# A change to a kernel

A Trainium2 kernel in raw Bass. Each change is traced through the code before it is run; then its result is given, and at the end why.

## The inputs

From the reference program:

~~~python
kernel_name = 'mk_adj_resnorm_d4_adj_r2_2a14a9'
~~~

The reference program's inputs, by name, type and shape:

~~~text
x: float32 [16, 512, 64]
adj: float32 [16, 512, 512]
nodemask: bool [16, 512]
L0_gnn_W1: float32 [64, 128]
L0_gnn_b1: float32 [128]
L0_gnn_W2: float32 [128, 64]
L0_gnn_b2: float32 [64]
L1_gnn_kernel: float32 [64, 64]
L2_gnn_gamma: float32 [64]
L2_gnn_beta: float32 [64]
L2_gnn_W: float32 [64, 64]
L2_gnn_b: float32 [64]
L3_gnn_W1: float32 [64, 64]
L3_gnn_b1: float32 [64]
L3_gnn_W2: float32 [64, 64]
L3_gnn_b2: float32 [64]
L3_gnn_W_ih: float32 [192, 64]
L3_gnn_b_ih: float32 [192]
L3_gnn_W_hh: float32 [192, 64]
L3_gnn_b_hh: float32 [192]
~~~

## The kernel

This version passes the check below. Parts that the changes do not touch are left out, as marked.

~~~python
# ... lines 1 to 4 stand in the diff
ACT = mybir.ActivationFunctionType
DT = mybir.dt
F32, F16, BF16, U16, I16, I32, U8 = DT.float32, DT.float16, DT.bfloat16, DT.uint16, DT.int16, DT.int32, DT.uint8
B, N, C, H = 16, 512, 64, 128
P = 128
NT = N // P
PAIRS = B // 2
G = 16
SPAN = N // G
WORD = 16
NH = N // WORD
K = 6
TRIM, KEEP = 10, 2
QW = (0.25, 0.5, 0.25)
EPS = 1e-5
SLOTS = 4
CW = 8
GROUPS = C // 8
STEEP = 64.0
TAUS = 3
FIRST, TAG = 0x7F80, 0x7C
DEEP = 6
HOT = 3
LEAD = (0, 4, 9, 14, 22)
SUM_AT = (4, 5, 6, 4)
LATE = LEAD[NT]
STEP = [LATE + n for n in (0, 1, 2, 4, 6, 7, 9, 11, 13, 14, 15, 17, 19, 21)]
# ... lines 32 to 34 left out
ROW_GROUP = (1, 1, 3, 3, 0, 0, 2, 2)
# ... lines 36 to 56 left out
def sides(t, p, r, d):
    m = sum(1 for i in range(r, N, 2 * p) if i + p + d <= N)
    low = t[:, :, 0:2 * p * m].rearrange("q a (m t w) -> q a m t w", t=2, w=p)[:, :, :, r // p, :]
    if r:
        high = t[:, :, r + d:r + d + 2 * p * m].rearrange("q a (m t w) -> q a m t w", t=2, w=p)[:, :, :, 0, :]
    else:
        high = t[:, :, 0:2 * p * m].rearrange("q a (m t w) -> q a m t w", t=2, w=p)[:, :, :, 1, :]
# ... lines 64 to 89 left out
def build(nc, x_in, adj_in, mask_in, w0a, b0a, w0b, b0b, k1, gamma, beta, w2, b2,
          w3a, b3a, w3b, b3b, w_ih, b_ih, w_hh, b_hh, out):
    ctx = ExitStack()
    with ctx:
# ... lines 94 to 101 left out
        x_all = sb("x_all", [P, NT, B, C], F32)
# ... lines 103 to 106 left out
        rowsum = sb("rowsum", [P, B, NT], F32)
        mask_t = sb("mask_t", [P, NT, B], F32)
# ... lines 109 to 116 left out
        rank_t = sb("rank_t", [P, NT, B, C], F16)
# ... lines 118 to 128 left out
        with ExitStack() as bank_ctx:
            ring_pair = bank_ctx.enter_context(nc.psum_tensor("ring", [P, 2, 512], F32))
            bcast = bank_ctx.enter_context(nc.psum_tensor("bcast", [P, 3, 512], F32))
# ... lines 132 to 134 left out
        nb_sum = nv_sum = ring[1][:, 0:NT]
        dense_bank = bcast[:, 2, :]
# ... lines 137 to 139 left out
        with sort_ctx:
# ... lines 141 to 144 left out
            steps, size = [], 0
# ... lines 146 to 172 left out
        upper, sel_a, sel_f, one_u, eq_bias = (views[n] for n in ("upper", "sel_a", "sel_f", "one_u", "eq_bias"))
        group_id, first_tag = (views[n].rearrange("p (g c) -> p g c", c=C) for n in ("group_id", "first_tag"))
# ... lines 175 to 179 left out
        change, first = late[:, 0:3, :], late[:, 3, :].bitcast(BF16)
# ... lines 181 to 186 left out
        small = sb("small", [P, 16, NT], F32)
        small_u = sb("small_u", [P, 4, NT], U16)
        mult3 = sb("mult3", [P, NT, 3], U16)
        low3 = sb("low3", [P, NT, 3], U16)
        frac3 = sb("frac3", [P, NT, 3], U16)
        limit = sb("limit", [P, NT, TAUS], F32)
        above = sb("above", [P, NT, TAUS], F32)
        weight = sb("weight", [P, 2, NT, 3, 2], F32)
        member = sb("member", [P, NT, 4, G * C], BF16)
        rank_u = sb("rank_u", [P, 3, NT, C], U16)
        group_of = sb("group_of", [P, NT, C], F16)
        shares = sb("shares", [P, 3, NT, C], BF16)
        cnt2 = sb("cnt2", [P, 2, G * C], F16)
        words = sb("words", [P, 3, G * C], U16)
        own = words[:, 0, :].bitcast(BF16).rearrange("p (g c) -> p g c", g=G)
# ... lines 202 to 218 left out
        agg = sb("agg", [P, NT, C], F32)
        sum_t = sb("sum_t", [P, N], F32)
        feat_t = sum_t[0:C, :]
        pre = sb("pre", [P, NT, C], F32)
        scaled = sb("scaled", [P, NT, C], F32)
        split3 = sb("split3", [P, 3, NT, C], BF16)
        stats = sb("stats", [P, NT, 6], F32)
        moments = sb("moments", [P, NT, 2], F32)
        inv = sb("inv", [P, 2, NT], F32)
# ... lines 228 to 238 left out
        rest = slots("rest", [P, NT, C], F32)
# ... lines 240 to 262 left out
        S = {n: sem(n) for n in names}
# ... lines 264 to 267 left out
        nb, en, f1, f2, s1, s2 = (small[:, n, :] for n in range(6))
        def xb(b):
            return x_all[:, :, b, :]
# ... lines 271 to 275 left out
        def _(sp):
            for t in range(0, NT, 2):
                sp.dma_start(x_all[:, t], x_in.rearrange("b (t p) c -> t p b c", p=P)[t]).then_inc(S["x_loaded"], 16)
# ... lines 279 to 295 left out
            sp.wait_ge(S["xT_ev"], PAIRS)
# ... lines 297 to 300 left out
            for h in range(2):
                for g8 in range(GROUPS):
                    for i in range(2):
                        to, at = sum_rows(g8) + 16 * i + 4 * (g8 % 4), C * h + 32 * i + 4 * g8
                        sp.dma_start(unspan[to:to + 4, :, h], span_of[at:at + 4, :]).then_inc(S["unspan_in"], 16)
# ... lines 306 to 314 left out
            def fine_part(g8, n, s, lo, hi):
                slots_of = fine_rows[:, :, :].rearrange("p (q s e) n -> p q s e n", s=2, e=2)
                row, to = s * C + 8 * g8, 32 * ROW_GROUP[g8] + 8 * n
# ... lines 318 to 373 left out
            for t in range(NT):
                sp.wait_ge(S["tile_done"], t + 1)
                sp.dma_start(out.rearrange("b (t p) c -> t p b c", p=P)[t], x_all[:, t]).then_inc(S["out_done"], 16)
            sp.wait_ge(S["out_done"], 64)
        @block.gpsimd
        def _(g):
            n = [0]
            def made(ins):
# ... lines 382 to 416 left out
            g.wait_ge(S["rankT_ev"], PAIRS)
# ... lines 418 to 422 left out
        def _(pe):
# ... lines 424 to 436 left out
            pe.wait_ge(S["xT_ev"], PAIRS)
            pe.wait_ge(S["consts_in"], 16)
            pe.wait_ge(S["cdone"], 3)
            def turn_ranks():
                pe.wait_ge(S["rank_ready"], 1)
                for a in range(PAIRS):
                    if a == 1:
                        pe.wait_ge(S["nv_read"], 1)
# ... lines 445 to 460 left out
            def units(l, n):
                while l is not None and issued[0] < n:
                    u = issued[0]
                    if u + 2 < UNITS:
                        spread(l, u + 2)
                    away(l, u)
                    lookup(l, u)
                    if u % 4 == 1 and u >= 5:
                        total(l, u // 4 - 1)
                    issued[0] += 1
# ... lines 471 to 509 left out
            def spread(l, u):
                k, g8 = unit(u)
                at = P * (g8 % 4)
                to, behind = spread_bank(l, u)
# ... lines 514 to 544 left out
            def total(l, m):
# ... lines 546 to 548 left out
                for u in range(4 * m, 4 * m + 4):
                    g8 = unit(u)[1]
                    to = sum_rows(g8)
# ... lines 552 to 617 left out
            def select(b, l):
# ... lines 619 to 640 left out
                pe.wait_ge(S["cw_ev"], NT * CW * b + NT * CW)
            def region(t, p, l, d):
# ... lines 643 to 684 left out
                if p is not None:
                    pe.wait_ge(S["member_ready"], NT * p + NT)
                    chunk(p, 0, 0)
                    pe.wait_ge(S["nv_read"], p + 1)
# ... lines 689 to 793 left out
        def _(act):
            run = nc.scalar.activation
            for t in range(1, NT, 2):
                act.dma_start(x_all[:, t], x_in.rearrange("b (t p) c -> t p b c", p=P)[t]).then_inc(S["x_loaded"], 16)
# ... lines 798 to 803 left out
            run(mask_t[:, :, :].rearrange(flat), bcast[:, 0, 0:NT * B], ACT.Copy).then_inc(S["mask_ready"], 1)
# ... lines 805 to 807 left out
            stays = 0
            for n, (p, r, d, m, at) in enumerate(steps):
                if r:
                    act.wait_ge(S["step_done"], n)
                    wait(act, S["stay_done"], stays)
# ... lines 813 to 816 left out
            def convert_one(b, i):
                run(adj_b[:, i, :], adj_f[:, i, :], ACT.Copy, accum_out=rowsum[:, b, i:i + 1]).then_inc(S["adjb_ready"], 1)
# ... lines 819 to 826 left out
            def keep_turned(b, lo, hi):
                if lo == 0:
                    act.wait_ge(S["cw_ps"], NT * CW * b)
                for j in range(lo, hi):
                    keep_one(b, j)
            def apart_from(b, i):
                if i == 0:
                    act.wait_ge(S["middle_ready"], b + 1)
                act.wait_ge(S["cnt_ps"], NT * b + i + 1)
                wait(act, S["drop_ready"], NT * b + i - 1)
                run(apart_of[:, i % 2, :], ring[i % 2][:, :], ACT.Abs, bias=s1[:, i:i + 1]).then_inc(S["apart_ready"], 1)
# ... lines 838 to 840 left out
            def replay():
                act.wait_ge(S["step_done"], len(steps))
                for e, (p, r, d, m, at) in enumerate(reversed(steps)):
                    if e >= 2:
                        act.wait_ge(S["swap_used"], e - 1)
                    run(swap[:, e % 2, 0:PAIRS * m * p], swapped[:, at:at + PAIRS * m * p], ACT.Copy).then_inc(S["swap_ready"], 1)
                    if e == twos:
                        act.wait_ge(S["twos_done"], 1)
                        run(perm[:, PAIRS // 2:, :].rearrange("q a (k t) -> q a t k", t=2), perm_2[:, PAIRS // 2:], ACT.Copy).then_inc(S["perm_made"], 1)
# ... lines 850 to 862 left out
                for a in range(PAIRS):
                    act.wait_ge(S["rankT_ps"], a + 1)
                    run(rank_t[:, :, 2 * a:2 * a + 2, :].rearrange("p t b c -> p t (b c)"),
                        ring[a % 2][:, :].bitcast(F16)[:, 0:N].rearrange("p (t q) -> p t q", t=NT), ACT.Copy).then_inc(S["rankT_ev"], 1)
            def chunk(b, i, n):
# ... lines 868 to 873 left out
                act.wait_ge(S["cw_ps"], NT * CW * b + u + 1)
# ... lines 875 to 877 left out
            def keep_sums(b, i):
                act.wait_ge(S["sums_ps"], 2 * (NT * b + i) + 2)
                run(result[:, 3, i, :, :].rearrange(flat).bitcast(BF16), first_sum, ACT.Copy).then_inc(S["sums_ev"], 1)
                run(result[:, 0, i, :, :].rearrange(flat), size_sum, ACT.Copy).then_inc(S["sums_ev"], 1)
            spread_to = [0]
            def units(l, n):
                while l is not None and spread_to[0] < min(n, UNITS + 2):
                    u = spread_to[0]
                    if u < UNITS:
                        spread(l, u)
                    if u >= 2 and not by_vector(l):
                        evict(l, u - 2)
                    spread_to[0] += 1
# ... lines 891 to 900 left out
            def hidden(d):
                act.wait_ge(S["h_ps"], d + 1)
                run(hid_t[:, :], dense_bank, ACT.Relu, bias=b0a_s[:, :]).then_inc(S["h_ev"], 1)
            def root_of(d, n):
                act.wait_ge(S["z_ready"], 3 * d + n + 1)
                run(inv[:, n % 2, :], small[:, 13 if n == 1 else 14, :], ACT.Sqrt).then_inc(S["sd_ready"], 1)
            def feature(d):
                act.wait_ge(S["x1T_ps"], d + 1)
                run(feat_t[:, :], dense_bank[0:C, :], ACT.Copy).then_inc(S["x1T_ev"], 1)
# ... lines 910 to 944 left out
            def region(t, p, l, d):
# ... lines 946 to 1022 left out
            run(root[:, :, :], rowsum[:, :, :], ACT.Sqrt).then_inc(S["roots2"], 1)
# ... lines 1024 to 1056 left out
        def _(dve):
            v = nc.vector
            tt, ts, stt = v.tensor_tensor, v.tensor_scalar, v.scalar_tensor_tensor
            count = [0]
            def did(ins):
                ins.then_inc(S["dve_chain"], 1)
                count[0] += 1
                return count[0]
            def need(n):
                if n > 0:
# ... lines 1067 to 1072 stand in the diff
                count[0] = 0
            def tell(name):
                need(count[0])
                v.engine_nop().then_inc(S[name], 1)
            dve.wait_ge(S["cdone"], 2)
            m31, m15, of16, own_p, own_32, less_16, less_8, is_16 = (at_f[:, n:n + 1] for n in range(8))
            did(ts(at_i[:, 1:2], at_i[:, 0:1], 15, None, ALU.bitwise_and))
            did(ts(at_i[:, 2:3], at_i[:, 0:1], 4, 3, ALU.logical_shift_right, ALU.bitwise_and))
            did(ts(at_i[:, 4:5], at_i[:, 0:1], 6, 4, ALU.logical_shift_right, ALU.logical_shift_left))
            did(ts(at_i[:, 3:4], at_i[:, 0:1], 31, None, ALU.bitwise_and))
            did(v.tensor_copy(own_p, at_i[:, 0:1]))
            need(count[0])
# ... lines 1085 to 1108 left out
            dve.wait_ge(S["xT_ev"], PAIRS)
            def apart(t, m, p):
                return t.rearrange("q (a m w) -> q a m w", a=PAIRS, w=p)
            stays = 0
            for n, (p, r, d, m, at) in enumerate(steps):
                lo, hi, _ = sides(keys[n % 2], p, r, d)
                new_lo, new_hi, _ = sides(keys[1 - n % 2], p, r, d)
                wait(dve, S["step_done"], n)
                wait(dve, S["stay_done"], stays)
# ... lines 1118 to 1124 left out
            dve.wait_ge(S["stay_done"], stays)
            ordered = keys[len(steps) % 2]
            dve.wait_ge(S["stage_out"], 16)
            dve.wait_ge(S["perm_made"], PAIRS)
# ... lines 1129 to 1143 left out
            def replay():
                for e, (p, r, d, m, at) in enumerate(reversed(steps)):
                    if e == twos:
                        tell("twos_done")
                        did(v.tensor_copy(perm[:, 0:PAIRS // 2, :].rearrange("q a (k t) -> q a t k", t=2), perm_2[:, 0:PAIRS // 2]))
                        dve.wait_ge(S["perm_made"], PAIRS + 1)
                    if p == 1:
                        plo = perm_2[:, :, r, 0:m].unsqueeze(3)
                        phi = (perm_2[:, :, 0, (d + 1) // 2:(d + 1) // 2 + m] if r else perm_2[:, :, 1, 0:m]).unsqueeze(3)
                    else:
                        plo, phi, _ = sides(perm, p, r, d)
                    de, sw = apart(delta[:, 0:PAIRS * m * p], m, p), apart(swap[:, e % 2, 0:PAIRS * m * p], m, p)
                    need(count[0])
                    then(tt(de, phi, plo, ALU.subtract))
                    dve.wait_ge(S["swap_ready"], e + 1)
                    tt(de, de, sw, ALU.mult).then_inc(S["swap_used"], 1)
                    dve.wait_ge(S["swap_used"], e + 1)
                    did(tt(plo, plo, de, ALU.add))
                    did(tt(phi, phi, de, ALU.subtract))
                    if e == 21:
                        dve.wait_ge(S["consts_in"], 16)
                        dve.wait_ge(S["cdone"], 3)
# ... lines 1166 to 1172 stand in the diff
                    if e in (29, 30):
# ... lines 1174 to 1207 stand in the diff
                for j in range(NT):
                    own_block = neigh_t[:, j, P * j:P * j + P]
                    did(tt(own_block, own_block, identb[:, :], ALU.is_gt))
# ... lines 1211 to 1227 stand in the diff
            def keep(b, j):
                dve.wait_ge(S["kept_made"], NT * b + j + 1)
                tt(kept_t[:, j, P * j:P * j + P], kept_t[:, j, P * j:P * j + P], identb[:, :], ALU.add).then_inc(S["kept_ready"], 1)
# ... lines 1231 to 1248 stand in the diff
                    dve.wait_ge(S["found_ps"], UNITS * l + u - DEEP + 1)
                ts(prod[:, u % DEEP, :], rows[u % 2][:, :], 0.0, None, ALU.max).then_inc(S["prod_by_dve"], 1)
            evicted = [0]
            def units(l, n):
                while l is not None and evicted[0] < n:
                    if by_vector(l):
                        evict(l, evicted[0])
                    evicted[0] += 1
            def select(b, i, l):
                cnt = cnt2[:, i % 2]
                last, starts = (G - 1) * C, picked[:, 3].bitcast(BF16)
                def pick(w):
                    did(tt(picked[:, w], below[:, :], change[:, w, :].unsqueeze(1).to_broadcast([P, TAUS, G * C]), ALU.mult))
                dve.wait_ge(S["cw_ev"], NT * CW * b + CW * i + 2)
# ... lines 1263 to 1266 left out
                for k in range(TAUS):
                    did(ts(below[:, k, 0:last], cnt[:, 0:last], limit[:, i, k:k + 1], None, ALU.is_le))
                dve.wait_ge(S["cw_ev"], NT * CW * b + CW * i + 6)
                need(count[0])
                did(tt(change[:, 1:3, 0:last], words[:, 1:3, 0:last], words[:, 1:3, C:], ALU.bitwise_xor))
                did(v.tensor_copy(change[:, 1:3, last:], words[:, 1:3, 0:C]))
                dve.wait_ge(S["cw_ev"], NT * CW * b + CW * i + CW)
                then(ts(first[:, :].bitcast(U16), first[:, :].bitcast(U16), FIRST, None, ALU.bitwise_and))
                tt(first_at[:, 0:last], first[:, C:], first_tag[:, 1:, :].rearrange(flat), ALU.mult).then_inc(S["tile_read"], 1)
                dve.wait_ge(S["tile_read"], NT * b + i + 1)
                need(count[0])
                tt(starts[:, :, 0:last], starts[:, :, 0:last], first_at[:, 0:last].unsqueeze(1).to_broadcast([P, TAUS, last]), ALU.mult).then_inc(S["first_picked"], 1)
                then(ts(sizes, cnt[:, 0:last], 1024.0, None, ALU.add))
                did(tt(sizes[:, C:], sizes[:, C:], cnt[:, 0:last - C], ALU.subtract))
                need(count[0])
                v.engine_nop().then_inc(S["cnt_read"], 1)
                units(l, LEAD[i + 1])
                need(count[0])
                wait(dve, S["sums_ps"], 2 * (NT * b + i))
                tt(picked[:, 0].bitcast(F16)[:, :, 0:last], below[:, :, 0:last], sizes.unsqueeze(1).to_broadcast([P, TAUS, last]), ALU.mult).then_inc(S["size_picked"], 1)
                pick(1)
                tt(picked[:, 2], below[:, :, :], change[:, 2, :].unsqueeze(1).to_broadcast([P, TAUS, G * C]), ALU.mult).then_inc(S["mask_used"], 1)
                need(count[0])
                dve.wait_ge(S["mask_used"], NT * b + i + 1)
                a = picked[:, 1:3].rearrange("p w k n -> p (w k) n")
                n = G * C // 2
                while n > C:
                    then(tt(a[:, :, 0:n], a[:, :, 0:n], a[:, :, n:2 * n], ALU.bitwise_xor))
                    n //= 2
                did(tt(result[:, 1:3, i, :, :], picked[:, 1:3, :, 0:C], picked[:, 1:3, :, C:2 * C], ALU.bitwise_xor))
# ... lines 1297 to 1301 left out
            def rows_of(t):
                return t.rearrange(q3, c=C)
            def sixteens(t):
                return t.rearrange("p (q b e) -> p q b e", b=4, e=16)
            def fours(t):
                return t.rearrange("p (q h a e) -> p h q a e", h=2, e=4, a=GROUPS)
            def coarse(s):
# ... lines 1309 to 1534 stand in the diff
            tell("l1_done")
            for b in range(B):
                dve.wait_ge(S["bT_ps"], b + 1)
                v.bn_stats(bn_stat[:, b, :], bank[b % 2][0:C, 0, :]).then_inc(S["bn_read"], 1)
            dve.wait_ge(S["bn_read"], B)
            then(v.bn_aggr(bn_mom[:, :], bn_stat[:, :, :].rearrange(flat)))
            then(ts(bn_s[:, 0:1], bn_mom[:, 1:2], EPS, None, ALU.add))
            tell("bn_var")
            dve.wait_ge(S["bn_dev"], 1)
            then(v.reciprocal(bn_s[:, 1:2], bn_s[:, 1:2]))
            then(tt(bn_s[:, 2:3], bn_s[:, 1:2], gamma_s[:, :], ALU.mult))
            then(tt(bn_s[:, 3:4], bn_s[:, 2:3], bn_mom[:, 0:1], ALU.mult))
            then(tt(bn_s[:, 3:4], beta_s[:, :], bn_s[:, 3:4], ALU.subtract))
# ... lines 1548 to 1555 left out
            v.engine_nop().then_inc(S["graph_done"], SLOTS)
            restart()
            def cut3(q, name):
# ... lines 1559 to 1561 left out
                tt(cut[q][:, 2], rest[q][:, :, :], cut[q][:, 1], ALU.subtract).then_inc(S[name], 1)
# ... lines 1563 to 1573 left out
            def stage(new, old, done):
                for q, b, g in new:
                    v.tensor_copy(cur[q][:, :, :], x_all[:, :, b, :]).then_inc(S["cur_ready"], 1)
# ... lines 1577 to 1589 left out
                for q, b, g in new:
# ... lines 1591 to 1597 left out
                    ts(dev[q][:, 0, :], mom[q][:, :, 1], EPS, None, ALU.add).then_inc(S["var_ready"], 1)
# ... lines 1599 to 1627 left out
            v.engine_nop().then_inc(S["last_var"], 1)
# ... lines 1629 to 1657 left out
~~~

## The check

Each version is built for the chip and then run in the instruction-level simulator with its race detector on. The run must end, and the outputs must be finite and agree with the reference within bounds. A version can fail by a data race, a semaphore race, a deadlock, NaN or inf, wrong values, a read of memory that it has not written, or a refusal by the build. The simulator fills memory that was never written with NaN and refuses most reads of bytes that still belong to an earlier tile.

## Change 1, to the kernel above

~~~diff
--- before.py
+++ after.py
@@ -1,4 +1,5 @@
 from contextlib import ExitStack
+from itertools import chain
 import concourse.bass as bass
 from concourse import mybir
 ALU = mybir.AluOpType
@@ -1067,6 +1068,17 @@
                     dve.wait_ge(S["dve_chain"], n)
             def then(ins):
                 need(did(ins))
+            def beside(ins, other):
+                n = did(ins)
+                next(other, None)
+                need(n)
+            def alone(other):
+                for _ in other:
+                    pass
+            def pause(n):
+                for _ in range(n):
+                    yield
+            nothing = iter(())
             def restart():
                 need(count[0])
                 dve.sem_clear(S["dve_chain"])
@@ -1166,7 +1178,7 @@
                         dve.wait_ge(S["mask_ready"], 2)
                         clear_own(0)
                     if e == 22:
-                        middles(0)
+                        alone(middles(0))
                     if e in (25, 27):
                         drop(0, e - 25)
                         drop(0, e - 24)
@@ -1174,34 +1186,52 @@
                         keep(0, 2 * (e - 29))
                         keep(0, 2 * (e - 29) + 1)
                     if e == 33:
-                        limits(0)
+                        alone(limits(0))
                 tell("rank_ready")
                 restart()
             def rank_bits(b):
-                then(v.tensor_copy(rank_u[:, 0], rank_t[:, :, b, :]))
-                did(ts(rank_u[:, 1], rank_u[:, 0], SPAN - 1, None, ALU.bitwise_and))
-                then(ts(rank_u[:, 2], rank_u[:, 0], 5, None, ALU.logical_shift_right))
-                did(v.tensor_copy(group_of[:, :, :], rank_u[:, 2]))
+                if b:
+                    dve.wait_ge(S["cw_ps"], NT * CW * b)
+                dve.wait_ge(S["rankT_ev"], PAIRS if b else 1)
+                whole = did(v.tensor_copy(rank_u[:, 0], rank_t[:, :, b, :]))
+                yield
+                need(whole)
+                inside = did(ts(rank_u[:, 1], rank_u[:, 0], SPAN - 1, None, ALU.bitwise_and))
+                yield
+                group = did(ts(rank_u[:, 2], rank_u[:, 0], 5, None, ALU.logical_shift_right))
+                yield
+                bit_at = did(ts(rank_u[:, 0], rank_u[:, 0], WORD - 1, None, ALU.bitwise_and))
+                yield
+                need(inside)
                 did(ts(shares[:, 2].bitcast(U16), rank_u[:, 1], -256.0, 16384.0, ALU.mult, ALU.add))
-                did(ts(rank_u[:, 0], rank_u[:, 0], WORD - 1, None, ALU.bitwise_and))
-                then(ts(rank_u[:, 1], rank_u[:, 1], 4, None, ALU.logical_shift_right))
-                then(tt(rank_u[:, 2], one_u[:, :].unsqueeze(1).to_broadcast([P, NT, C]), rank_u[:, 0], ALU.logical_shift_left))
-                then(tt(shares[:, 1], rank_u[:, 2], rank_u[:, 1], ALU.mult))
-                then(tt(shares[:, 0], rank_u[:, 2], shares[:, 1], ALU.subtract))
+                yield
+                need(group)
+                group = did(v.tensor_copy(group_of[:, :, :], rank_u[:, 2]))
+                yield
+                word = did(ts(rank_u[:, 1], rank_u[:, 1], 4, None, ALU.logical_shift_right))
+                yield
+                need(max(bit_at, group))
+                bit_at = did(tt(rank_u[:, 2], one_u[:, :].unsqueeze(1).to_broadcast([P, NT, C]), rank_u[:, 0], ALU.logical_shift_left))
+                yield
+                need(max(word, bit_at))
+                high = did(tt(shares[:, 1], rank_u[:, 2], rank_u[:, 1], ALU.mult))
+                yield
+                need(high)
+                did(tt(shares[:, 0], rank_u[:, 2], shares[:, 1], ALU.subtract))
+                yield
             def members(b, j):
-                if j == 0:
-                    if b:
-                        dve.wait_ge(S["cw_ps"], NT * CW * b)
-                    dve.wait_ge(S["rankT_ev"], PAIRS if b else 1)
-                    rank_bits(b)
                 spread_g = group_of[:, j].unsqueeze(1).to_broadcast([P, G, C])
                 if j:
                     dve.wait_ge(S["member_ready"], NT * b + j)
-                did(tt(own[:, :, :], spread_g, group_id[:, :, :], ALU.is_equal))
+                need(count[0] - 1)
+                made = did(tt(own[:, :, :], spread_g, group_id[:, :, :], ALU.is_equal))
+                yield
                 did(tt(member[:, j, 0, :].rearrange("p (g c) -> p g c", g=G), spread_g, group_id[:, :, :], ALU.is_le))
-                need(count[0] - 1)
+                yield
+                need(made)
                 tt(member[:, j, 1:4, :].rearrange("p s (g c) -> p s g c", g=G), own[:, :, :].unsqueeze(1).to_broadcast([P, 3, G, C]),
                    shares[:, :, j, :].unsqueeze(2).to_broadcast([P, 3, G, C]), ALU.mult).then_inc(S["member_ready"], 1)
+                yield
             def clear_own(b):
                 dve.wait_ge(S["adjT_ev"], NT * b + NT)
                 dve.wait_ge(S["adj_out"], 16 * b + 16)
@@ -1211,17 +1241,33 @@
                 tell("neighT_ready")
             def middles(b):
                 dve.wait_ge(S["nb_ps"], b + 1)
-                did(ts(en, nb_sum, float(TRIM), None, ALU.is_gt))
-                then(ts(small_u[:, 0, :], nb_sum, 1.0, None, ALU.add))
-                tell("nb_read")
-                did(tt(en, en, mask_t[:, :, b], ALU.mult))
-                then(ts(small_u[:, 1, :], small_u[:, 0, :], 1, None, ALU.logical_shift_right))
-                did(ts(f1, small_u[:, 1, :], 1.5, 1.0, ALU.mult, ALU.add))
-                then(ts(f2, small_u[:, 1, :], 0.5, None, ALU.mult))
-                did(tt(f1, f1, en, ALU.mult))
-                then(tt(s2, f2, en, ALU.mult))
-                then(ts(s1, f1, -1.0, 1.0, ALU.mult, ALU.add))
-                tell("middle_ready")
+                many = did(ts(en, nb_sum, float(TRIM), None, ALU.is_gt))
+                yield
+                step = did(ts(small_u[:, 0, :], nb_sum, 1.0, None, ALU.add))
+                yield
+                need(step)
+                v.engine_nop().then_inc(S["nb_read"], 1)
+                need(many)
+                many = did(tt(en, en, mask_t[:, :, b], ALU.mult))
+                yield
+                step = did(ts(small_u[:, 1, :], small_u[:, 0, :], 1, None, ALU.logical_shift_right))
+                yield
+                need(step)
+                first_mark = did(ts(f1, small_u[:, 1, :], 1.5, 1.0, ALU.mult, ALU.add))
+                yield
+                second_mark = did(ts(f2, small_u[:, 1, :], 0.5, None, ALU.mult))
+                yield
+                need(max(many, first_mark))
+                first_mark = did(tt(f1, f1, en, ALU.mult))
+                yield
+                need(second_mark)
+                second_mark = did(tt(s2, f2, en, ALU.mult))
+                yield
+                need(first_mark)
+                first_mark = did(ts(s1, f1, -1.0, 1.0, ALU.mult, ALU.add))
+                yield
+                need(max(first_mark, second_mark))
+                v.engine_nop().then_inc(S["middle_ready"], 1)
             def drop(b, i):
                 dve.wait_ge(S["apart_ready"], NT * b + i + 1)
                 stt(out=drop1[:, i, :], in0=apart_of[:, i % 2, :], scalar=s2[:, i:i + 1], in1=adj_b[:, i, :], op0=ALU.is_equal, op1=ALU.mult).then_inc(S["drop_ready"], 1)
@@ -1231,18 +1277,28 @@
             def limits(b):
                 dve.wait_ge(S["nv_ps"], b + 1)
                 for t in range(3):
-                    did(ts(mult3[:, :, t], nv_sum, float(t + 1), -float(t + 1), ALU.mult, ALU.add))
-                tell("nv_read")
-                did(ts(low3[:, :, :], mult3[:, :, :], 2, None, ALU.logical_shift_right))
-                then(ts(frac3[:, :, :], mult3[:, :, :], 3, None, ALU.bitwise_and))
+                    last = did(ts(mult3[:, :, t], nv_sum, float(t + 1), -float(t + 1), ALU.mult, ALU.add))
+                    yield
+                need(last)
+                v.engine_nop().then_inc(S["nv_read"], 1)
+                low = did(ts(low3[:, :, :], mult3[:, :, :], 2, None, ALU.logical_shift_right))
+                yield
+                rest = did(ts(frac3[:, :, :], mult3[:, :, :], 3, None, ALU.bitwise_and))
+                yield
+                need(low)
                 did(ts(limit[:, :, :], low3[:, :, :], 0.0, None, ALU.add))
-                then(ts(above[:, :, :], low3[:, :, :], 1.0, None, ALU.add))
+                yield
+                did(ts(above[:, :, :], low3[:, :, :], 1.0, None, ALU.add))
+                yield
+                need(rest)
+                upper = [0] * 3
                 for t in range(3):
-                    did(ts(weight[:, b % 2, :, t, 1], frac3[:, :, t], QW[t] / 4, None, ALU.mult))
-                need(count[0])
+                    upper[t] = did(ts(weight[:, b % 2, :, t, 1], frac3[:, :, t], QW[t] / 4, None, ALU.mult))
+                    yield
                 for t in range(3):
+                    need(upper[t])
                     did(ts(weight[:, b % 2, :, t, 0], weight[:, b % 2, :, t, 1], -1.0, QW[t], ALU.mult, ALU.add))
-                need(count[0])
+                    yield
             def evict(l, u):
                 dve.wait_ge(S["row_ps"], UNITS * l + u + 1)
                 if u >= DEEP:
@@ -1309,226 +1365,256 @@
                 return idx[:, :, :, :, 0, :].rearrange("p t (q s) b e -> p t q s b e", s=2)[:, :, :, s].rearrange("p t q b e -> p (t q) b e")
             def fine(s):
                 return idx_b[:, :, :].rearrange("p t (q s a h e) -> p t q s a h e", s=2, h=2, e=4, a=GROUPS)[:, :, :, s].rearrange("p t q a h e -> p h (t q) a e")
-            def pop(word, x2, x4, x8, t):
-                then(ts(t, word, 1, 0x5555, ALU.logical_shift_right, ALU.bitwise_and))
-                then(tt(x2, word, t, ALU.subtract))
+            def pop(word, x2, x4, x8, t, other):
+                beside(ts(t, word, 1, 0x5555, ALU.logical_shift_right, ALU.bitwise_and), other)
+                beside(tt(x2, word, t, ALU.subtract), other)
                 did(ts(t, x2, 2, 0x3333, ALU.logical_shift_right, ALU.bitwise_and))
-                then(ts(x4, x2, 0x3333, None, ALU.bitwise_and))
-                then(tt(x4, x4, t, ALU.add))
-                then(ts(t, x4, 4, None, ALU.logical_shift_right))
-                then(tt(t, t, x4, ALU.add))
-                then(ts(x8, t, 0x0F0F, None, ALU.bitwise_and))
+                beside(ts(x4, x2, 0x3333, None, ALU.bitwise_and), other)
+                beside(tt(x4, x4, t, ALU.add), other)
+                beside(ts(t, x4, 4, None, ALU.logical_shift_right), other)
+                beside(tt(t, t, x4, ALU.add), other)
+                beside(ts(x8, t, 0x0F0F, None, ALU.bitwise_and), other)
             cx, wl, wh, nf = r3(0), r3(1), r3(2), r3(3)
             x2, x4, x8, t, r, bit, sh, upper_half, a_of = tmp
             blk, mixed, step = x2, sh, x4
             rest_of, pos, none_left, base, next_at, nf_tag = cx, wh, bit, sh, x4, x8
-            def bits_start(t_of):
+            def bits_start(t_of, other):
                 if t_of:
                     dve.wait_ge(S["idxT_ps"], TURNS * t_of)
-                then(ts(t, cx, 1023, None, ALU.bitwise_and))
+                beside(ts(t, cx, 1023, None, ALU.bitwise_and), other)
                 lim = limit[:, :, :].rearrange("p i t -> p (i t)").unsqueeze(2).to_broadcast([P, NT * TAUS, C])
-                then(tt(rows_of(r), lim, rows_of(t), ALU.subtract))
-            def bits_first(l):
-                pop(wl, x2, x4, x8, t)
-                did(ts(t, x8, 8, None, ALU.logical_shift_right))
-                need(count[0])
-                then(tt(t, t, x8, ALU.add))
-                then(ts(t, t, 31, None, ALU.bitwise_and))
-                then(tt(bit, r, t, ALU.is_ge))
+                beside(tt(rows_of(r), lim, rows_of(t), ALU.subtract), other)
+            def bits_first(other):
+                pop(wl, x2, x4, x8, t, other)
                 did(ts(blk, cx, 10, 1, ALU.logical_shift_right, ALU.logical_shift_left))
-                then(tt(t, t, bit, ALU.mult))
+                beside(ts(t, x8, 8, None, ALU.logical_shift_right), other)
+                beside(tt(t, t, x8, ALU.add), other)
                 did(tt(mixed, wl, wh, ALU.bitwise_xor))
-                units(l, STEP[3])
-                did(ts(step, bit, 0.0, None, ALU.is_equal))
-                then(tt(r, r, t, ALU.subtract))
-                then(ts(t.bitcast(I16), bit, -1.0, None, ALU.mult))
-                did(tt(a_of, blk, bit, ALU.add))
+                beside(ts(t, t, 31, None, ALU.bitwise_and), other)
+                beside(tt(bit, r, t, ALU.is_ge), other)
+                beside(tt(t, t, bit, ALU.mult), other)
+                stays = did(ts(step, bit, 0.0, None, ALU.is_equal))
+                beside(tt(r, r, t, ALU.subtract), other)
+                flags = did(ts(t.bitcast(I16), bit, -1.0, None, ALU.mult))
+                a_made = did(tt(a_of, blk, bit, ALU.add))
+                need(stays)
                 did(tt(upper_half, wh, step, ALU.mult))
-                then(tt(t, t, mixed, ALU.bitwise_and))
-                then(tt(wl, wl, t, ALU.bitwise_xor))
+                need(flags)
+                beside(tt(t, t, mixed, ALU.bitwise_and), other)
+                need(a_made)
                 did(ts(coarse(0), sixteens(a_of), -16.0, None, ALU.add))
-            def bits_second():
-                then(ts(t, x8, 255, None, ALU.bitwise_and))
-                then(tt(bit, r, t, ALU.is_ge))
-                did(tt(t, t, bit, ALU.mult))
-                then(ts(sh, bit, 3, None, ALU.logical_shift_left))
-                then(tt(r, r, t, ALU.subtract))
-            def narrow(field, size):
-                then(tt(t, field, sh, ALU.logical_shift_right))
-                then(ts(t, t, 2 ** size - 1, None, ALU.bitwise_and))
-                then(tt(bit, r, t, ALU.is_ge))
-                did(tt(t, t, bit, ALU.mult))
-                then(ts(bit, bit, size // 2, None, ALU.logical_shift_left))
+                beside(tt(wl, wl, t, ALU.bitwise_xor), other)
+            def bits_second(other):
+                beside(ts(t, x8, 255, None, ALU.bitwise_and), other)
+                beside(tt(bit, r, t, ALU.is_ge), other)
+                kept = did(tt(t, t, bit, ALU.mult))
+                beside(ts(sh, bit, 3, None, ALU.logical_shift_left), other)
+                need(kept)
+                beside(tt(r, r, t, ALU.subtract), other)
+            def narrow(field, size, other):
+                beside(tt(t, field, sh, ALU.logical_shift_right), other)
+                beside(ts(t, t, 2 ** size - 1, None, ALU.bitwise_and), other)
+                beside(tt(bit, r, t, ALU.is_ge), other)
+                kept = did(tt(t, t, bit, ALU.mult))
+                beside(ts(bit, bit, size // 2, None, ALU.logical_shift_left), other)
+                need(kept)
                 did(tt(r, r, t, ALU.subtract))
-                then(tt(sh, sh, bit, ALU.add))
-            def bits_last():
-                then(tt(t, wl, sh, ALU.logical_shift_right))
-                then(ts(t, t, 1, None, ALU.bitwise_and))
-                then(tt(bit, r, t, ALU.is_ge))
-                then(tt(pos, sh, bit, ALU.add))
+                beside(tt(sh, sh, bit, ALU.add), other)
+            def bits_last(other):
+                beside(tt(t, wl, sh, ALU.logical_shift_right), other)
+                beside(ts(t, t, 1, None, ALU.bitwise_and), other)
+                beside(tt(bit, r, t, ALU.is_ge), other)
+                beside(tt(pos, sh, bit, ALU.add), other)
+            def bits_next(b, other):
+                beside(tt(rest_of, wl, pos, ALU.logical_shift_right), other)
+                did(ts(a_of.bitcast(I16), a_of, 16.0, -126.0, ALU.mult, ALU.add))
+                beside(ts(rest_of, rest_of, 1, None, ALU.logical_shift_right), other)
+                did(ts(next_at, nf, 8, None, ALU.logical_shift_right))
+                beside(ts(none_left, rest_of, 0.0, None, ALU.is_equal), other)
+                tag = did(ts(nf_tag, nf, TAG, None, ALU.bitwise_and))
+                beside(tt(upper_half, upper_half, none_left, ALU.mult), other)
+                based = did(stt(out=base, in0=none_left, scalar=15.0, in1=pos, op0=ALU.mult, op1=ALU.max))
+                beside(tt(rest_of, rest_of, upper_half, ALU.add), other)
+                need(max(tag, based))
+                beside(ts(t, rest_of, -1.0, 0.0, ALU.add, ALU.max), other)
+                a_made = did(tt(a_of.bitcast(I16), a_of.bitcast(I16), base, ALU.add))
+                beside(ts(t, t, 0xFFFF, None, ALU.bitwise_xor), other)
+                tag = did(stt(out=nf_tag.bitcast(I16), in0=nf_tag, scalar=8.0, in1=next_at, op0=ALU.mult, op1=ALU.subtract))
+                beside(tt(t, t, rest_of, ALU.bitwise_and), other)
+                lowest = did(v.tensor_copy(x2.bitcast(BF16), t))
                 for h in range(2):
                     did(ts(fine(0)[:, h], fours(pos)[:, h], 0.0, None, ALU.add))
-            def bits_next(b, l):
-                then(tt(rest_of, wl, pos, ALU.logical_shift_right))
-                units(l, STEP[13])
-                did(ts(a_of.bitcast(I16), a_of, 16.0, -126.0, ALU.mult, ALU.add))
-                then(ts(rest_of, rest_of, 1, None, ALU.logical_shift_right))
-                did(ts(next_at, nf, 8, None, ALU.logical_shift_right))
-                then(ts(none_left, rest_of, 0.0, None, ALU.is_equal))
-                did(ts(nf_tag, nf, TAG, None, ALU.bitwise_and))
-                then(tt(upper_half, upper_half, none_left, ALU.mult))
-                did(stt(out=base, in0=none_left, scalar=15.0, in1=pos, op0=ALU.mult, op1=ALU.max))
-                then(tt(rest_of, rest_of, upper_half, ALU.add))
-                then(ts(t, rest_of, -1.0, 0.0, ALU.add, ALU.max))
-                did(tt(a_of.bitcast(I16), a_of.bitcast(I16), base, ALU.add))
-                then(ts(t, t, 0xFFFF, None, ALU.bitwise_xor))
-                did(stt(out=nf_tag.bitcast(I16), in0=nf_tag, scalar=8.0, in1=next_at, op0=ALU.mult, op1=ALU.subtract))
-                then(tt(t, t, rest_of, ALU.bitwise_and))
-                units(l, STEP[13])
-                then(v.tensor_copy(x2.bitcast(BF16), t))
-                then(ts(x2, x2, 7, None, ALU.logical_shift_right))
-                then(tt(a_of.bitcast(I16), a_of.bitcast(I16), x2, ALU.add))
-                then(tt(r.bitcast(I16), a_of.bitcast(I16), nf_tag.bitcast(I16), ALU.max))
-                did(ts(t, r, 15, None, ALU.bitwise_and))
-                then(ts(r, r, 4, None, ALU.logical_shift_right))
+                need(lowest)
+                beside(ts(x2, x2, 7, None, ALU.logical_shift_right), other)
+                need(a_made)
+                beside(tt(a_of.bitcast(I16), a_of.bitcast(I16), x2, ALU.add), other)
+                need(tag)
+                beside(tt(r.bitcast(I16), a_of.bitcast(I16), nf_tag.bitcast(I16), ALU.max), other)
+                low_bits = did(ts(t, r, 15, None, ALU.bitwise_and))
+                beside(ts(r, r, 4, None, ALU.logical_shift_right), other)
+                need(low_bits)
+                placed = did(ts(coarse(1), sixteens(r), -16.0, None, ALU.add))
                 for h in range(2):
                     did(ts(fine(1)[:, h], fours(t)[:, h], 0.0, None, ALU.add))
-                then(ts(coarse(1), sixteens(r), -16.0, None, ALU.add))
+                need(placed)
                 x16 = idx[:, :, :, :, 0, :].rearrange("p t k b e -> p (t k) b e")
                 squared = pool12[:, temps_at:temps_at + 2 * big].bitcast(F16).rearrange("p (q b e) -> p q b e", b=4, e=16)
-                then(tt(squared, x16, x16, ALU.mult))
+                beside(tt(squared, x16, x16, ALU.mult), other)
                 weight_of = weight[:, b % 2].rearrange("p i t s -> p (i t s)").unsqueeze(2).to_broadcast([P, NT * K, 16])
                 for n in range(4):
                     did(stt(out=idx[:, :, :, n, 1, :].rearrange("p t k e -> p (t k) e"), in0=squared[:, :, n, :], scalar=-0.5, in1=weight_of,
                             op0=ALU.mult, op1=ALU.add))
-            def norm_a():
+            def norm_a(made):
+                seen = [0] * NT
                 for i in range(NT):
-                    did(v.bn_stats(stats[:, i, :], pre[:, i, :]))
-                need(count[0])
+                    need(made[i])
+                    seen[i] = did(v.bn_stats(stats[:, i, :], pre[:, i, :]))
+                    yield
                 for i in range(NT):
-                    did(v.bn_aggr(moments[:, i, :], stats[:, i, :]))
-                need(count[0])
-                then(ts(small[:, 14, :], moments[:, :, 1], EPS, None, ALU.add))
-                tell("z_ready")
+                    need(seen[i])
+                    last = did(v.bn_aggr(moments[:, i, :], stats[:, i, :]))
+                    yield
+                need(last)
+                last = did(ts(small[:, 14, :], moments[:, :, 1], EPS, None, ALU.add))
+                yield
+                need(last)
+                v.engine_nop().then_inc(S["z_ready"], 1)
             def norm_b(to):
-                then(v.reciprocal(inv[:, 0, :], inv[:, 0, :]))
+                inverse = did(v.reciprocal(inv[:, 0, :], inv[:, 0, :]))
+                yield
+                need(inverse)
                 for i in range(NT):
-                    did(ts(to[:, i, :], pre[:, i, :], moments[:, i, 0:1], inv[:, 0, i:i + 1], ALU.subtract, ALU.mult))
-                need(count[0])
+                    last = did(ts(to[:, i, :], pre[:, i, :], moments[:, i, 0:1], inv[:, 0, i:i + 1], ALU.subtract, ALU.mult))
+                    yield
+                need(last)
             def ffn_end(l):
                 dve.wait_ge(S["y_ps"], l + 1)
+                made = [0] * NT
                 for i in range(NT):
-                    did(stt(out=pre[:, i, :], in0=dense_bank[:, C * i:C * i + C], scalar=mask_t[:, i, l:l + 1], in1=x_all[:, i, l, :], op0=ALU.mult, op1=ALU.add))
-                need(count[0])
-                norm_a()
+                    made[i] = did(stt(out=pre[:, i, :], in0=dense_bank[:, C * i:C * i + C], scalar=mask_t[:, i, l:l + 1], in1=x_all[:, i, l, :],
+                                      op0=ALU.mult, op1=ALU.add))
+                    yield
+                yield from norm_a(made)
+            def degree(l):
+                one_more = did(ts(small[:, 12, :], rowsum[:, l, :], 1.0, None, ALU.add))
+                yield
+                need(one_more)
+                did(ts(small[:, 11, :], small[:, 12, :], 0.0, None, ALU.is_gt))
+                yield
+                last = did(ts(small[:, 13, :], small[:, 12, :], 1e-30, None, ALU.max))
+                yield
+                need(last)
             def gcn_start(l):
+                v.engine_nop().then_inc(S["z_ready"], 1)
                 dve.wait_ge(S["sd_ready"], 3 * l + 1)
-                norm_b(pre)
-                tell("x1_ready")
-                then(ts(small[:, 12, :], rowsum[:, l, :], 1.0, None, ALU.add))
-                did(ts(small[:, 11, :], small[:, 12, :], 0.0, None, ALU.is_gt))
-                then(ts(small[:, 13, :], small[:, 12, :], 1e-30, None, ALU.max))
-                tell("z_ready")
+                yield from norm_b(pre)
+                v.engine_nop().then_inc(S["x1_ready"], 1)
                 dve.wait_ge(S["sd_ready"], 3 * l + 2)
-                then(v.reciprocal(inv[:, 1, :], inv[:, 1, :]))
-                then(tt(inv[:, 1, :], inv[:, 1, :], small[:, 11, :], ALU.mult))
+                inverse = did(v.reciprocal(inv[:, 1, :], inv[:, 1, :]))
+                yield
+                need(inverse)
+                inverse = did(tt(inv[:, 1, :], inv[:, 1, :], small[:, 11, :], ALU.mult))
+                yield
+                need(inverse)
             def gcn_middle(l):
                 dve.wait_ge(S["tr_ps"], l + 1)
                 product = dense_bank[:, 0:NT * C].rearrange("p (t c) -> p t c", t=NT)
-                then(tt(scaled[:, :, :], product, inv[:, 1, :].unsqueeze(2).to_broadcast([P, NT, C]), ALU.mult))
-                split()
-                tell("split_ready")
-            def split():
-                then(v.tensor_copy(split3[:, 0], scaled[:, :, :]))
-                then(tt(agg[:, :, :], scaled[:, :, :], split3[:, 0], ALU.subtract))
-                then(v.tensor_copy(split3[:, 1], agg[:, :, :]))
-                then(tt(split3[:, 2], agg[:, :, :], split3[:, 1], ALU.subtract))
+                made = did(tt(scaled[:, :, :], product, inv[:, 1, :].unsqueeze(2).to_broadcast([P, NT, C]), ALU.mult))
+                yield
+                need(made)
+                made = did(v.tensor_copy(split3[:, 0], scaled[:, :, :]))
+                yield
+                need(made)
+                made = did(tt(agg[:, :, :], scaled[:, :, :], split3[:, 0], ALU.subtract))
+                yield
+                need(made)
+                made = did(v.tensor_copy(split3[:, 1], agg[:, :, :]))
+                yield
+                need(made)
+                made = did(tt(split3[:, 2], agg[:, :, :], split3[:, 1], ALU.subtract))
+                yield
+                need(made)
+                v.engine_nop().then_inc(S["split_ready"], 1)
             def gcn_end(l):
                 dve.wait_ge(S["gcn_ev"], l + 1)
-                then(tt(pre[:, :, :], pre[:, :, :], scaled[:, :, :], ALU.add))
-                norm_a()
+                made = did(tt(pre[:, :, :], pre[:, :, :], scaled[:, :, :], ALU.add))
+                yield
+                yield from norm_a([made] * NT)
             def gcn_done(l):
                 dve.wait_ge(S["sd_ready"], 3 * l + 3)
-                norm_b(xb(l))
-            def region(t_of, p, l, d):
-                units(l, STEP[0])
-                if t_of is not None:
-                    need(count[0])
-                    dve.wait_ge(S["sums_ev"], 2 * (NT * t_of + NT))
-                    bits_start(t_of)
-                units(l, STEP[1])
-                if p is not None:
-                    members(p, 0)
-                units(l, STEP[2])
-                if t_of is not None:
-                    bits_first(l)
+                yield from norm_b(xb(l))
+            def ahead(t_of, p, l, d):
+                first = chain(rank_bits(p), members(p, 0)) if p is not None else pause(10)
+                ffn = chain(degree(d), ffn_end(d)) if d is not None else nothing
+                start = chain(pause(1), gcn_start(d)) if d is not None else nothing
+                need(count[0])
+                dve.wait_ge(S["sums_ev"], 2 * (NT * t_of + NT))
+                other = chain(first, ffn)
+                bits_start(t_of, other)
+                bits_first(other)
+                alone(other)
+                pop(wl, x2, x4, x8, t, start)
+                if p is not None:
+                    clear_own(p)
+                alone(start)
+                other = chain(pause(1), members(p, 1)) if p is not None else nothing
+                bits_second(other)
+                if p is not None:
+                    middle = middles(p)
+                    narrow(x4, 4, middle)
+                    alone(middle)
+                    alone(other)
+                else:
+                    narrow(x4, 4, nothing)
+                other = gcn_middle(d) if d is not None else nothing
+                narrow(x2, 2, other)
+                alone(other)
+                if p is not None:
+                    drop(p, 0)
+                    alone(members(p, 2))
+                    drop(p, 1)
+                    other = members(p, 3)
+                    bits_last(other)
+                    drop(p, 2)
+                    alone(other)
+                    drop(p, 3)
+                    for j in range(NT):
+                        keep(p, j)
+                    other = chain(pause(2), limits(p))
+                else:
+                    bits_last(nothing)
+                    other = nothing
+                ending = chain(gcn_end(d), pause(2), gcn_done(d)) if d is not None else nothing
+                other = chain(other, ending)
+                bits_next(t_of, other)
+                tell("idx_ready")
+                alone(other)
+                restart()
+            def behind(l, d):
                 units(l, STEP[3])
-                if d is not None:
-                    ffn_end(d)
-                units(l, STEP[4])
-                if t_of is not None:
-                    pop(wl, x2, x4, x8, t)
-                    bits_second()
-                if p is not None:
-                    clear_own(p)
+                alone(degree(d))
+                alone(ffn_end(d))
                 units(l, STEP[5])
-                if d is not None:
-                    gcn_start(d)
-                if p is not None:
-                    middles(p)
-                if p is not None:
-                    members(p, 1)
-                units(l, STEP[6])
+                alone(gcn_start(d))
                 units(l, STEP[7])
-                if d is not None:
-                    gcn_middle(d)
-                if p is not None:
-                    drop(p, 0)
-                    drop(p, 1)
-                units(l, STEP[8])
-                if p is not None:
-                    members(p, 2)
-                    drop(p, 2)
-                    drop(p, 3)
-                units(l, STEP[9])
-                if t_of is not None:
-                    narrow(x4, 4)
-                units(l, STEP[10])
-                if p is not None:
-                    keep(p, 0)
-                    keep(p, 1)
-                if t_of is not None:
-                    narrow(x2, 2)
-                units(l, STEP[11])
-                if p is not None:
-                    keep(p, 2)
-                    keep(p, 3)
-                    members(p, 3)
-                    limits(p)
+                alone(gcn_middle(d))
                 units(l, STEP[12])
-                if t_of is not None:
-                    bits_last()
-                if d is not None:
-                    gcn_end(d)
-                units(l, STEP[13])
-                if t_of is not None:
-                    bits_next(t_of, l)
-                    tell("idx_ready")
+                alone(gcn_end(d))
                 units(l, UNITS)
-                if d is not None:
-                    gcn_done(d)
+                alone(gcn_done(d))
                 evicted[0] = 0
                 restart()
             replay()
+            alone(rank_bits(0))
             for j in range(NT):
-                members(0, j)
+                alone(members(0, j))
             for b in range(B):
                 l, d = b - 1 if b else None, b - 2 if b > 1 else None
                 for i in range(NT):
                     select(b, i, l)
-                region(b, b + 1 if b + 1 < B else None, l, d)
-            region(None, None, B - 1, B - 2)
-            region(None, None, None, B - 1)
+                ahead(b, b + 1 if b + 1 < B else None, l, d)
+            behind(B - 1, B - 2)
+            behind(None, B - 1)
             for q in range(SLOTS):
                 for t in (cur_t, mid_t, msg_t):
                     did(v.memset(t[q][C:C + 1, :], 1.0))
~~~

### Trace

1. The diff in order.
 - An import of `chain`.
 - Helpers `beside`, `alone`, `pause` and `nothing`.
 - In `replay`, `alone(...)` goes around `middles(0)` and `limits(0)`.
 - `rank_bits` and `members` become generators over `rank_u`, `shares`, `group_of`, `words[:,0]` and `member`. The `cw_ps` and `rankT_ev` waits move into `rank_bits`.
 - `middles` and `limits` become generators over `small`, `small_u`, `mult3`, `low3`, `frac3`, `limit`, `above` and `weight`.
 - `pop` and the `bits_*` functions take `other`, and their `units` calls disappear.
 - `norm_a`, `norm_b`, `ffn_end`, `gcn_*` and a new `degree` are generators.
 - `region` splits into `ahead` (no `units`, no `evicted` reset) and `behind` (both kept).
 - The main loop calls `ahead` 16 times, then `behind(B - 1, B - 2)` and `behind(None, B - 1)`.

2. `beside(ins, other)`: the argument is issued, `n = did(ins)` counts it, `next(other, None)` issues a piece, and `need(n)` waits for the older count. Does anything read `ins` too early? The piece runs before `need(n)`, so it must touch other buffers. The bits use `cx, wl, wh, nf` and `tmp`; the pieces use `rank_u`, `small`, `pre` and similar. No overlap shows in the printed names: `weight`, which `bits_next` reads and `limits` writes beside it, is used in different halves.

3. `rank_bits`: `need(whole)` precedes both readers of `rank_u[:, 0]`. The in-place `bit_at` comes after those readers in program order, with no wait for `group` between. `rank_u[:, 2]` is overwritten only after `need(max(bit_at, group))`, where `group` is by then the copy to `group_of`. `high` waits on `max(word, bit_at)`. `shares[:, 0]` waits on `high`. Likely closed.

4. `members(p, 0)` after `rank_bits`: `need(count[0] - 1)` may leave the `shares[:, 0]` write pending. `own` reads only `group_of` and `group_id`, and the multiply reading `shares` follows `need(made)`, whose number is above that write's. For j = 1, 2, 3 `member_ready >= NT*b + j` protects `own` from being rewritten under its reader. Closed.

5. `middles`: `many` is awaited before the mask product. `nb_read` follows `need(step)`, and `step` is later than `many`, so both PSUM reads of `nb_sum` are finished. `f1`, `s2` and `s1` each wait on their source, and `middle_ready` waits on the later of the two. In `limits`, `nv_read` follows the third read of `nv_sum`. `low3` is awaited before `limit`, `rest` before `weight[..., 1]`, and `upper[t]` before `weight[..., 0]`. The locals `rest`, `upper` and `step` shadow only inside their functions. Closed.

6. `bits_first`: `blk` is `x2`, written after `pop` has read `x2` into `x4`. `step` is `x4`, written after `pop` is done with it. `mixed` is `sh`, and at least one `need` on a later number precedes its read. `upper_half` waits on `stays`, and `coarse(0)` waits on `a_made`. Closed.

7. `bits_next`: `nf_tag` in `x8` and `base` in `sh` are covered by `need(max(tag, based))`. `x2` is shifted after `need(lowest)`, and the add follows `need(a_made)`. The max waits on the new `tag`. `x16` reads the coarse half after `need(placed)`, with `coarse(0)` much older. Closed.

8. Graph pieces: `degree` writes `small[:, 13]` before `ffn_end`, and `z_ready` is raised once at the end of `norm_a` and once at the start of `gcn_start`. ACT's `root_of(d, 1)` waits for `3*d + 2`, by which point `need(last)` in `degree` has passed. Counts per `d`: `norm_a`, `gcn_start`, `norm_a` = 3, as before. `gcn_done` now waits `sd_ready >= 3*l + 3` possibly before `idx_ready`. Whether ACT issues that root before it waits for work that follows `idx_ready` depends on its `region`, which is left out, so this stays open.

9. Eviction counter. The code has `evicted = [0]` and `while l is not None and evicted[0] < n: if by_vector(l): evict(l, evicted[0]); evicted[0] += 1`. The old `region` ran `units(l, UNITS)` and then `evicted[0] = 0`. Does anything reset it in `ahead`? `ahead` ends with `tell("idx_ready")`, `alone(other)`, `restart()`. `restart` does `need(count[0])`, `sem_clear` and `count[0] = 0` only. There is no reset.

10. By hand, with `LEAD = (0, 4, 9, 14, 22)`. At b = 0, l is None and the counter stays 0. At b = 1, l = 0, `select` calls `units(0, 4)`, `units(0, 9)`, `units(0, 14)` and `units(0, 22)`, so the counter ends at 22. `ahead(1, ...)` leaves 22. At b = 2, l = 1, all four calls find `22 < n` false and do nothing. The same holds through b = 15. Then `behind(15, 14)` starts with `units(15, STEP[3])`, where STEP[3] = 22 + 4 = 26. The loop runs u = 22, 23, 24, 25. Units 0 to 21 of l = 15 are never visited on the vector engine.

11. Does that matter? It does for each l with `by_vector(l)` true. The definition is left out. ACT's `units` skips exactly those: `if u >= 2 and not by_vector(l): evict(l, u - 2)`. So for such an l nobody evicts a skipped unit. If l = 15 is such an l, units 0..21 have no evictor. If an l from 1 to 14 is, none of its units is evicted; if l = 0 is, only 22 are. Every true value therefore loses evictions. Only an always-false `by_vector` is harmless, and then `evict` and the loops kept in `behind` would have no use. Their retention in `behind`, and only there at full length, fits l = 15.

12. Followed to the failure for l = 15: DVE waits `row_ps >= UNITS*15 + 23`, then `found_ps >= UNITS*15 + 17`. Row results go to `rows[u % 2]`, two buffers. PE issues `spread(l, u + 2)`, `away(l, u)`, `lookup(l, u)` in order, and unit 2 reuses `rows[0]`, so it needs unit 0 evicted to `prod[:, 0]`, signalled by `prod_by_dve`, which `evict(15, 0)` should raise first. The exact PE wait is in left-out lines, but `found_ps` for unit 16 cannot follow without products of units 0 to 16. PE stands at an early unit while DVE waits for unit 22: a cycle, before any output of graph 15.

13. Remaining: no new buffer is allocated, so space is unchanged. The operands are the old ones, with no new engine or memory pairing.

14. Weighing: the data orders in steps 2 to 8 close apart from the unseen ACT order in step 8, which would also be a hang. The stale `evicted[0] = 22` is certain from the printed lines, and harmless only if `by_vector` is never true. The forecast is a deadlock at the vector engine's first `row_ps` wait in `behind(15, 14)`.

Verdict before the run: it deadlocks (chance of passing: 14 in 100).

### Result

The version deadlocked.

~~~text
DeadlockException: Deadlock detected!
simulate(): machine quiescent with 33 timeline(s) still parked — deadlock:
  core 0 I-1750: parked on SemWait { wait: SyncWait { sync_type: semaphore, id: 180, ant_name: Some("g_ps"), wait_mode: sem_ge_imm, wait_value: Some(60), wait_reg: None }, receive_overhead_ns: 0 }
  core 0 I-18429: parked on SemWait { wait: SyncWait { sync_type: semaphore, id: 160, ant_name: Some("prod_by_dve"), wait_mode: sem_ge_imm, wait_value: Some(1), wait_reg: None }, receive_overhead_ns: 29 }
  core 0 I-27094: parked on SemWait { wait: SyncWait { sync_type: semaphore, id: 153, ant_name: Some("bc_ps"), wait_mode: sem_ge_i
~~~

## Trying a fix

Steps 9 to 12 found this: `prod_by_dve >= 1` is the wait for a first vector-engine product, likely PE's for unit 0 of graph 15. `g_ps >= 60` likely stalls behind it; the cut `bc_ps` line settles nothing. `ahead` must reset `evicted`, as `region` did.

~~~diff
--- before.py
+++ after.py
@@ -1590,4 +1590,5 @@
                 tell("idx_ready")
                 alone(other)
+                evicted[0] = 0
                 restart()
             def behind(l, d):
~~~

With the counter at 0, `behind(15, 14)` starts at unit 0, so `prod_by_dve` can reach 1 and PE can go on. The reset emits no instruction and takes no space. The risk is a left-out `by_vector` that is also true for an earlier graph, whose units past 22 `ahead` never evicts, or a fault in the unreached tail. The calls in `behind` keep the old order, so passing is likely. Chance of passing: 87 in 100.

The patched version passed the check.

The run confirms the cure: graph 15 is evicted from unit 0, with no order added, no overlap lost and the split of `region` kept; it was not run on a chip. "`ahead` must reset `evicted`" is too strong: a reset at the head of `behind` would also precede the use. "The calls in `behind` keep the old order" has exceptions: the work of `degree` stood inside `gcn_start` and now comes before `ffn_end`, and `gcn_start` now raises `z_ready` before its first `sd_ready` wait. That `prod_by_dve` is PE's wait and that `g_ps` stalls behind it stay guesses about left-out lines.

## Why change 1 failed

The deciding rule comes from the code: each unit of a graph needs one evictor, counted from 0. `units` advances `evicted[0]` even where `by_vector(l)` is false, so a graph evicted elsewhere still moves the counter. Before the change, each `region` ended its own count with `units(l, UNITS)` and `evicted[0] = 0`. A chip would hang too, since the missing increments are absent from the instruction stream.

The trace in hindsight. Steps 9 and 10 decided it, and they hold: no reset in `ahead`, the counter at 22 after l = 0, and `behind` starting at unit 22. Step 12's values recount correctly: 22 + 1 = 23 for `row_ps`, and 22 - 6 + 1 = 17 for `found_ps`.

Steps 11 and 12 rested on left-out lines, the body of `by_vector` and the tensor engine's wait on the products. In the patched version the vector engine visits no unit from 22 on of graphs 0 to 14, and ACT skips every graph for which `by_vector` is true. Its pass therefore bears out that `by_vector` is false for l = 0 to 14. The reset can change the emitted program only through `evict`, so the deadlock without it and the pass with it also show that `by_vector` is true for l = 15. The printed part of the message does not show the vector engine's own `row_ps` wait, which stays inferred from the code. Step 8's open doubt about ACT issuing the last root before `idx_ready` is settled for the simulator by the patched version, which keeps that order and ends.

To carry over. When a loop body is split and some copies lose the calls that finish and reset a progress counter, list every remaining caller that advances it, including ones in untouched functions, and carry its value by hand to the next real use.
